# A change to a kernel

A Trainium2 kernel in raw Bass. Each change is traced through the code before it is run; then its result is given, and at the end why.

## The inputs

From the reference program:

~~~python
kernel_name = 'mk_lm_tower_d1_tok_ids1024_r4_a6d61a'
~~~

The reference program's inputs, by name, type and shape:

~~~text
x: int32 [8, 256]
L0_tok_emb: float32 [8000, 256]
L0_tok_pos_emb: float32 [1024, 256]
L0_tok_A_diag: float32 [4, 64]
L0_tok_B: float32 [4, 256, 64]
L0_tok_C: float32 [4, 64, 256]
L0_tok_D: float32 [4, 256, 256]
L0_tok_w1: float32 [4, 256, 1024]
L0_tok_b1: float32 [4, 1024]
L0_tok_w2: float32 [4, 1024, 256]
L0_tok_b2: float32 [4, 256]
L0_tok_ln1_s: float32 [4, 256]
L0_tok_ln1_b: float32 [4, 256]
L0_tok_ln2_s: float32 [4, 256]
L0_tok_ln2_b: float32 [4, 256]
L0_tok_lnf_s: float32 [256]
L0_tok_lnf_b: float32 [256]
L0_attn_Wq: float32 [256, 256]
L0_attn_Wk: float32 [256, 256]
L0_attn_Wv: float32 [256, 256]
L0_attn_Wo: float32 [256, 256]
L0_attn_gamma: float32 [16]
L0_ffn_wqkv: float32 [2, 256, 1536]
L0_ffn_q_scale: float32 [2, 64]
L0_ffn_k_scale: float32 [2, 64]
L0_ffn_wo: float32 [2, 512, 256]
L0_ffn_ln_g: float32 [2, 256]
L0_ffn_ln_b: float32 [2, 256]
L0_ffn_w1: float32 [2, 256, 1364]
L0_ffn_b1: float32 [2, 1364]
L0_ffn_w2: float32 [2, 682, 256]
L0_ffn_b2: float32 [2, 256]
~~~

## The kernel

This version passes the check below. Parts that the changes do not touch are left out, as marked.

~~~python
import concourse.bass as bass
from concourse import mybir
from contextlib import ExitStack
import numpy as np
F32 = mybir.dt.float32
F32R = mybir.dt.float32r
I32 = mybir.dt.int32
U32 = mybir.dt.uint32
ALU = mybir.AluOpType
ACT = mybir.ActivationFunctionType
AX = mybir.AxisListType
ds = bass.ds
P = 128
NT = 16
GT = 4
GTOK = GT * P
NG = NT // GT
D = 256
DC = D // P
EPS = 1e-5
def reach(eng, sem, value, sem2=None, value2=None):
# ... lines 22 to 25 left out
    eng.wait_ge(sem, 1)
    eng.wait_ge(sem, value)
    if sem2 is not None:
        eng.wait_ge(sem2, value2)
def attention_raw(raw):
    return (raw[:, 0:DC * 3 * D].rearrange("p (c n) -> p c n", c=DC),
            raw[:, DC * 3 * D:DC * 3 * D + 4 * D].rearrange("p (q n) -> p q n", q=4))
def tower_phase(nc, sems, X, dram, raw, wa):
    L, S, F = 4, 64, 1024
# ... lines 35 to 41 stand in the diff
        def sem(name):
            sems.append(nc.alloc_semaphore("t_" + name))
            return sems[-1]
        raw_b = sb("raw_b", [P, DC, S])
        raw_c = sb("raw_c", [P, D])
        raw_d = sb("raw_d", [P, DC, D])
        raw_1 = sb("raw_1", [P, DC, F])
        raw_2 = sb("raw_2", [P, FC, D])
        b_cat = sb("b_cat", [P, DC, 2 * S], F32R)
        c_hi = sb("c_hi", [P, D], F32R)
        c_top = sb("c_top", [P, D], F32R)
        c_cat = sb("c_cat", [P, D], F32R)
        top = sb("top", [P, D])
        d_hi = sb("d_hi", [P, DC, D], F32R)
        d_lo = sb("d_lo", [P, DC, D], F32R)
        w1_hi = sb("w1_hi", [P, DC, F], F32R)
        w1_lo = sb("w1_lo", [P, DC, F], F32R)
        w2_hi = sb("w2_hi", [P, FC, D], F32R)
        w2_lo = sb("w2_lo", [P, FC, D], F32R)
        ln_all = sb("ln_all", [P, 4, L * DC])
        ln_cur = sb("ln_cur", [P, 4, DC])
# ... lines 63 to 69 stand in the diff
        neghalf = sb("neghalf", [P, GT])
        ids = sb("ids", [P, NT], I32)
        idm = sb("idm", [P, NT])
        idf = sb("idf", [P, NT])
        idx = sb("idx", [P, NT], U32)
        pos = sb("pos", [P, 2, D])
        ident = sb("ident", [P, P])
        st = [sb(f"st{k}", [P, GT, 6]) for k in (1, 2)]
        mv = [sb(f"mv{k}", [P, GT, 2]) for k in (1, 2)]
        ve = [sb(f"ve{k}", [P, GT]) for k in (1, 2)]
        rs = [sb(f"rs{k}", [P, GT]) for k in (1, 2)]
        xn = [sb(f"xn{k}", [P, GT, D]) for k in (1, 2)]
        nf = [sb(f"nf{k}", [P, DC, GTOK]) for k in (1, 2)]
        nh = [sb(f"nh{k}", [P, DC, GTOK], F32R) for k in (1, 2)]
        nl = [sb(f"nl{k}", [P, DC, GTOK], F32R) for k in (1, 2)]
        hs = sb("hs", [P, GTOK])
        hs_hi = sb("hs_hi", [P, GTOK], F32R)
        hs_cat = sb("hs_cat", [P, GTOK], F32R)
        gf = sb("gf", [P, 2, GTOK])
        g_hi = sb("g_hi", [P, 4, GTOK], F32R)
        g_lo = sb("g_lo", [P, 4, GTOK], F32R)
        def bank(name, n=1):
            return ctx.enter_context(nc.psum_tensor("t_" + name, [P, n, 512], F32))
        ps_t = bank("ps_t", 2)
        ps_u = bank("ps_u")
        ps_f = bank("ps_f", 2)
# ... lines 96 to 101 stand in the diff
        w1_h, w1_split, w2_h, w2_split = sem("w1_h"), sem("w1_split"), sem("w2_h"), sem("w2_split")
        cur_ready = sem("cur_ready")
        x_ready, xb_ready, xy_ready = sem("x_ready"), sem("xb_ready"), sem("xy_ready")
        st_done = [sem(f"st_done{k}") for k in (1, 2)]
        mv_done = [sem(f"mv_done{k}") for k in (1, 2)]
        ve_done = [sem(f"ve_done{k}") for k in (1, 2)]
        rs_done = [sem(f"rs_done{k}") for k in (1, 2)]
        xn_ready = [sem(f"xn_ready{k}") for k in (1, 2)]
        t_full = [sem(f"t_full{k}") for k in (1, 2)]
        nf_done = [sem(f"nf_done{k}") for k in (1, 2)]
        n_split = [sem(f"n_split{k}") for k in (1, 2)]
        pf_free = sem("pf_free")
        u_full, scanned, hs_hi_done, hs_twin, hs_split = sem("u_full"), sem("scanned"), sem("hs_hi_done"), sem("hs_twin"), sem("hs_split")
        y_full, f_full = sem("y_full"), sem("f_full")
        g_hi_done, g_split, g_used = sem("g_hi_done"), sem("g_split"), sem("g_used")
        raw_w, raw_o = attention_raw(raw)
        wa_raw, wa_zero, wa_h, wa_l = sem("wa_raw"), sem("wa_zero"), sem("wa_h"), sem("wa_l")
        wa_parts = [(wa[0][:, c, :], wa[1][:, c, :], raw_w[:, c, :]) for c in range(DC)]
        wa_parts += [(wa[2][:, 2 * c:2 * c + 2, :], wa[3][:, 2 * c:2 * c + 2, :], raw_o[:, 2 * c:2 * c + 2, :]) for c in range(2)]
        def tiles(g):
            return range(GT * g, GT * g + GT)
        block = ctx.enter_context(nc.Block())
        def front_parts(eng, l):
            eng.tensor_copy(b_cat[:, :, 0:S], raw_b[:, :, :])
            eng.tensor_copy(c_hi[:, :], raw_c[:, :])
            eng.tensor_tensor(c_top[:, :], raw_c[:, :], top[:, :], ALU.mult)
            eng.tensor_copy(d_hi[:, :, :], raw_d[:, :, :]).then_inc(front_hi, 1)
            eng.wait_ge(front_hi, l + 1)
            eng.tensor_tensor(b_cat[:, :, S:2 * S], raw_b[:, :, :], b_cat[:, :, 0:S].bitcast(F32), ALU.subtract)
            eng.tensor_tensor(c_cat[:, :], raw_c[:, :], c_top[:, :].bitcast(F32), ALU.subtract)
            eng.tensor_tensor(d_lo[:, :, :], raw_d[:, :, :], d_hi[:, :, :].bitcast(F32), ALU.subtract).then_inc(front_split, 1)
        def num(l, g):
            return l * STEPS + g
        def after(l, g, k):
            return (l + (g + k) // STEPS, (g + k) % STEPS)
# ... lines 137 to 143 stand in the diff
                sp.dma_start(raw_b[:, :, :], dram["L0_tok_B"][l].rearrange("(c p) s -> p c s", p=P)).then_inc(raw_front, 16)
# ... lines 145 to 150 stand in the diff
                if l >= 1:
# ... lines 152 to 157 stand in the diff
                    wo = dram["L0_attn_Wo"].rearrange("(q j d) n -> j d q n", j=4, d=16)
                    for j in range(4):
                        sp.dma_start(raw_o[32 * j:32 * j + 16, :, :], wo[j]).then_inc(wa_raw, 16)
        @block.tensor
        def _(pe):
            def transposes(k, l, g):
                n = num(l, g)
                pe.wait_ge(xn_ready[k], n + 1)
                if k == 0:
                    pe.wait_ge(nf_done[1], n * DC + 1)
                for c in range(DC):
                    for t in range(GT):
                        mm = pe.transpose(ps_t[:, c, t * P:(t + 1) * P], xn[k][:, t, c * P:(c + 1) * P], ident[:, :])
                mm.then_inc(t_full[k], 1)
            def state_in(l, g):
                n = num(l, g)
                if g == 0:
                    pe.wait_ge(front_split, l + 1)
                pe.wait_ge(n_split[0], n * 2 + 2)
                pe.wait_ge(scanned, n + 1)
                for c in range(DC):
# ... lines 179 to 184 stand in the diff
                pe.wait_ge(hs_twin, n + 1)
                for t in range(GT):
                    tok = slice(t * P, (t + 1) * P)
                    out = ps_t[:, t // 2, (t % 2) * D:(t % 2 + 1) * D]
                    passes = [(nh[0][:, c, tok], w[:, c, :]) for c in range(DC) for w in (d_hi, d_lo)]
                    passes += [(nl[0][:, c, tok], d_hi[:, c, :]) for c in range(DC)]
                    passes += [(hs_hi[:, tok], c_hi[:, :]), (hs_cat[:, tok], c_cat[:, :])]
                    for i, (a, w) in enumerate(passes):
                        mm = pe.matmul(out, a, w, start=(t % 2 == 0 and i == 0),
                                       stop=(t % 2 == 1 and i == len(passes) - 1), skip_group_check=True)
                mm.then_inc(y_full, 1)
            def hidden(l, g, j):
# ... lines 197 to 199 left out
                if j == 0:
                    pe.wait_ge(n_split[1], n * 2 + 2)
                pe.wait_ge(pf_free, n * FC + j + 1)
                col = slice(j * P, (j + 1) * P)
                for c in range(DC):
                    pe.matmul(ps_f[:, j % 2, :], w1_hi[:, c, col], nh[1][:, c, :], start=(c == 0), stop=False)
                    pe.matmul(ps_f[:, j % 2, :], w1_lo[:, c, col], nh[1][:, c, :], start=False, stop=False)
                    mm = pe.matmul(ps_f[:, j % 2, :], w1_hi[:, c, col], nl[1][:, c, :], start=False, stop=(c == DC - 1))
                mm.then_inc(f_full, 1)
            def output(l, g, j):
# ... lines 210 to 212 left out
                if j == 0:
                    pe.wait_ge(x_ready, n + NG)
                pe.wait_ge(g_split, n * FC + j + 3)
                for t in range(GT):
                    tok = slice(t * P, (t + 1) * P)
                    out = ps_o[:, t // 2, (t % 2) * D:(t % 2 + 1) * D]
                    pe.matmul(out, g_hi[:, j % 4, tok], w2_hi[:, j, :], start=(j == 0 and t % 2 == 0), stop=False, skip_group_check=True)
                    pe.matmul(out, g_hi[:, j % 4, tok], w2_lo[:, j, :], start=False, stop=False, skip_group_check=True)
                    mm = pe.matmul(out, g_lo[:, j % 4, tok], w2_hi[:, j, :], start=False,
                                   stop=(j == FC - 1 and t % 2 == 1), skip_group_check=True)
                mm.then_inc(g_used, 1)
            def step(l, g, front):
# ... lines 225 to 229 left out
                for j in range(2, FC):
                    hidden(l, g, j)
                    if front and j == 3:
                        state_in(*nx)
                    if front and j == 4:
                        state_out(*nx)
                    if front and j == FC - 1:
                        transposes(1, *nx)
                    output(l, g, j - 2)
                output(l, g, FC - 2)
                output(l, g, FC - 1)
            for s in (t_full[0], t_full[1], nf_done[0], nf_done[1], scanned):
# ... lines 242 to 250 stand in the diff
                    step(l, g, True)
            for g in range(STEPS):
                step(L - 1, g, g < STEPS - 1)
        @block.scalar
        def _(act):
            def spread(k, l, g):
                n = num(l, g)
                act.wait_ge(t_full[k], n + 2)
                for c in range(DC):
                    s = ln_cur[:, 2 * k, c:c + 1]
                    b = ln_cur[:, 2 * k + 1, c:c + 1]
                    act.activation(nf[k][:, c, :], ps_t[:, c, :], ACT.Identity, bias=b, scale=s)
                    ins = act.activation(nh[k][:, c, :], ps_t[:, c, :], ACT.Identity, bias=b, scale=s)
                    ins.then_inc(nf_done[k], 1)
            def state_hi(l, g):
                act.wait_ge(scanned, num(l, g) + 2)
                act.activation(hs_hi[:, :], hs[:, :], ACT.Copy).then_inc(hs_hi_done, 1)
                act.activation(hs_cat[0:S, :], hs[0:S, :], ACT.Copy).then_inc(hs_twin, 1)
            def gelu(l, g, j):
# ... lines 270 to 273 left out
                act.activation(gf[:, j % 2, :], ps_f[:, j % 2, :], ACT.Gelu, bias=fb_cur[:, j:j + 1]).then_inc(pf_free, 1)
                act.wait_ge(pf_free, n + 3)
                act.activation(g_hi[:, j % 4, :], gf[:, j % 2, :], ACT.Copy).then_inc(g_hi_done, 1)
            def take_ln(l, count):
                act.activation(ln_cur[:, :, :], ln_all[:, :, ds(l * DC, DC)], ACT.Copy).then_inc(cur_ready, 1)
                act.wait_ge(cur_ready, count)
            def take_fb(l, count):
                act.activation(fb_cur[:, :], fb_all[:, ds(l * FC, FC)], ACT.Copy).then_inc(cur_ready, 1)
                act.wait_ge(cur_ready, count)
            def w1_hi_part(l, j, used):
# ... lines 284 to 286 left out
                act.activation(w1_hi[:, :, j * P:(j + 1) * P], raw_1[:, :, j * P:(j + 1) * P], ACT.Copy).then_inc(w1_h, 1)
            def w2_hi_part(l, j, used):
# ... lines 289 to 291 left out
                act.activation(w2_hi[:, j, :], raw_2[:, j, :], ACT.Copy).then_inc(w2_h, 1)
            def step(l, g, front):
# ... lines 294 to 299 left out
                if prep:
                    act.wait_ge(nf_done[1], num(l, g) * DC + DC + 1)
                    take_ln(l + 1, l * 2 + 3)
                for j in range(FC):
                    gelu(l, g, j)
                    if front and j == 1:
                        spread(0, *nx)
                    if front and j == 3:
                        state_hi(*nx)
                    if prep:
                        w1_hi_part(l + 1, j, n + j + 1)
                        if j >= 3:
                            w2_hi_part(l + 1, j - 3, n + 4 + j - 2)
                if front:
                    spread(1, *nx)
                if prep:
                    for j in range(FC - 3, FC):
                        w2_hi_part(l + 1, j, n + 4 + j + 1)
# ... lines 318 to 341 stand in the diff
            for g in range(STEPS):
                step(L - 1, g, g < STEPS - 1)
        @block.vector
        def _(dve):
            def grp(g):
                return X[:, GT * g:GT * g + GT, :]
            def stats(k, l, g):
                n = num(l, g)
                if k == 0:
                    reach(dve, x_ready, n + 1)
                else:
                    reach(dve, xy_ready, n + 1)
                for t in range(GT):
                    ins = dve.bn_stats(st[k][:, t, :], X[:, GT * g + t, :])
                ins.then_inc(st_done[k], 1)
                reach(dve, st_done[k], n + 1)
                for t in range(GT):
                    ins = dve.bn_aggr(mv[k][:, t, :], st[k][:, t, :])
                ins.then_inc(mv_done[k], 1)
                dve.wait_ge(mv_done[k], n + 1)
                dve.tensor_scalar(ve[k][:, :], mv[k][:, :, 1], EPS, None, ALU.add).then_inc(ve_done[k], 1)
            def norm(k, l, g):
                n = num(l, g)
                dve.wait_ge(rs_done[k], n + 1)
                dve.wait_ge(t_full[k], n + 1)
                for t in range(GT):
                    ins = dve.tensor_scalar(xn[k][:, t, :], X[:, GT * g + t, :], mv[k][:, t, 0:1], rs[k][:, t:t + 1],
                                            ALU.subtract, ALU.mult)
                ins.then_inc(xn_ready[k], 1)
            def spread_lo(k, l, g):
                n = num(l, g)
                for c in range(DC):
                    dve.wait_ge(nf_done[k], n * DC + c + 2)
                    dve.tensor_tensor(nl[k][:, c, :], nf[k][:, c, :], nh[k][:, c, :].bitcast(F32),
                                      ALU.subtract).then_inc(n_split[k], 1)
            def scan(l, g):
                n = num(l, g)
                dve.wait_ge(u_full, n + 1)
                dve.tensor_tensor_scan(hs[:, :], decay[:, :], ps_u[:, 0, :], 0.0, ALU.mult, ALU.add).then_inc(scanned, 1)
            def state_lo(l, g):
                n = num(l, g)
                dve.wait_ge(hs_hi_done, n + 1)
                dve.tensor_tensor(hs_cat[S:2 * S, :], hs[0:S, :], hs_hi[0:S, :].bitcast(F32), ALU.subtract).then_inc(hs_split, 1)
            def add_state(l, g):
                n = num(l, g)
                dve.wait_ge(y_full, n + 1)
# ... lines 388 to 391 left out
            def gelu_lo(l, g, j):
                n = num(l, g) * FC + j
                dve.wait_ge(g_hi_done, n + 1)
                dve.tensor_tensor(g_lo[:, j % 4, :], gf[:, j % 2, :], g_hi[:, j % 4, :].bitcast(F32),
                                  ALU.subtract).then_inc(g_split, 1)
            def add_output(l, g):
# ... lines 398 to 403 left out
                ins.then_inc(x_ready, 1)
            def set_decay(l, count):
                dve.tensor_scalar(decay[:, :], keep[:, :], a_all[:, ds(l, 1)], None, ALU.mult).then_inc(s_decay, 1)
                dve.wait_ge(s_decay, count)
            def step(l, g, front, ahead):
# ... lines 409 to 429 left out
                if ahead:
                    stats(0, *n2)
                gelu_lo(l, g, 7)
                if front:
                    spread_lo(1, *nx)
# ... lines 435 to 438 left out
            dve.tensor_scalar(idm[:, :], ids[:, :], 0.0, float(V), ALU.is_lt, ALU.mult).then_inc(s_idm, 1)
            dve.wait_ge(s_idm, 1)
            dve.tensor_tensor(idf[:, :], ids[:, :], idm[:, :], ALU.add).then_inc(s_idf, 1)
            dve.wait_ge(s_idf, 1)
            dve.tensor_scalar(idx[:, :], idf[:, :], 0.0, float(V - 1), ALU.max, ALU.min).then_inc(s_idx, 1)
# ... lines 444 to 447 left out
            dve.memset(top[0:S, :], 1.0)
            dve.memset(top[S:2 * S, :], 0.0).then_inc(s_keep, 1)
            dve.wait_ge(s_keep, 4)
            dve.wait_ge(raw_front, 64)
            front_parts(dve, 0)
            dve.wait_ge(s_pos, 16)
            def add_positions(g):
                dve.wait_ge(s_gather[g], 16 * GT)
                for h in range(2):
# ... lines 457 to 479 stand in the diff
            for g in range(STEPS):
                step(L - 1, g, g < STEPS - 1, g < STEPS - 2)
        @block.gpsimd
        def _(pool):
            def rstd(k, l, g):
                pool.wait_ge(ve_done[k], num(l, g) + 1)
                pool.tensor_tensor(rs[k][:, :], ve[k][:, :], neghalf[:, :], ALU.pow).then_inc(rs_done[k], 1)
            def add_bias(l, g):
                reach(pool, xn_ready[1], num(l, g) + 1)
                for t in tiles(g):
                    ins = pool.tensor_tensor(X[:, t, :], X[:, t, :], b2_all[:, ds(l * D, D)], ALU.add)
                ins.then_inc(xb_ready, 1)
            def split_front(l):
                pool.wait_ge(raw_front, l * 64 + 64)
                reach(pool, y_full, l * STEPS)
                front_parts(pool, l)
            def w1_lo_part(l, j):
                pool.wait_ge(w1_h, l * FC + j + 1)
                col = slice(j * P, (j + 1) * P)
                pool.tensor_tensor(w1_lo[:, :, col], raw_1[:, :, col], w1_hi[:, :, col].bitcast(F32), ALU.subtract).then_inc(w1_split, 1)
            def w2_lo_part(l, j):
                pool.wait_ge(w2_h, l * FC + j + 1)
                pool.tensor_tensor(w2_lo[:, j, :], raw_2[:, j, :], w2_hi[:, j, :].bitcast(F32), ALU.subtract).then_inc(w2_split, 1)
            def step(l, g, front, ahead):
                nx, n2 = after(l, g, 1), after(l, g, 2)
                prep = front and g == STEPS - 1
                if prep:
                    for j in range(4):
                        w1_lo_part(l + 1, j)
                if front and g == STEPS - 2 and ahead:
                    split_front(l + 1)
                if front:
                    rstd(1, *nx)
                    add_bias(*nx)
                if ahead:
                    rstd(0, *n2)
                if prep:
                    for j in range(4, FC):
                        w1_lo_part(l + 1, j)
                    for j in range(FC):
                        w2_lo_part(l + 1, j)
                if isinstance(l, int):
                    pool.wait_ge(wa_h, g + 1)
                    hi, lo, whole = wa_parts[g]
# ... lines 524 to 548 stand in the diff
                for g in range(STEPS):
                    step(l, g, True, True)
            for g in range(STEPS):
                step(L - 1, g, g < STEPS - 1, g < STEPS - 2)
def attention_phase(nc, sems, X, dram, wa, out, raw, qkv):
    H, HD = 16, 16
    ROW = 64
    HP = H // 2
    QUAD, HQ = 4, H // 4
# ... lines 558 to 560 left out
    STOK = ST * P
    SCORES = 3 * P
    BANKS = 4
    SLOTS = 8
    VECS = 3
# ... lines 566 to 568 left out
    with ExitStack() as ctx:
        def sb(name, shape, dt=F32):
            return ctx.enter_context(nc.sbuf_tensor("a_" + name, shape, dt))
        def sem(name):
            sems.append(nc.alloc_semaphore("a_" + name))
            return sems[-1]
# ... lines 575 to 580 left out
        ident = sb("ident", [P, P])
        st = [sb(f"st{k}", [P, ST, 6]) for k in range(2)]
        mv = [sb(f"mv{k}", [P, ST, 2]) for k in range(2)]
        ve = [sb(f"ve{k}", [P, ST]) for k in range(2)]
        rs = [sb(f"rs{k}", [P, ST]) for k in range(2)]
        xn = [sb(f"xn{k}", [P, ST, D]) for k in range(2)]
        nh = sb("nh", [P, DC, STOK], F32R)
        nl = sb("nl", [P, DC, STOK], F32R)
# ... lines 589 to 600 left out
        s_vec, s_ident, s_gsc, s_half, s_pad, s_stored = (sem(x) for x in ("vec", "ident", "gsc", "half", "pad", "stored"))
        s_qkv, qkv_h = sem("qkv"), sem("qkv_h")
        st_done, mv_done, ve_done, rs_done, xn_ready = ([sem(f"{x}{k}") for k in range(2)] for x in ("st", "mv", "ve", "rs", "xn"))
        h_mul, h_ready = sem("h_mul"), sem("h_ready")
        t_full, nh_done, n_split = sem("t_full"), sem("nh_done"), sem("n_split")
        qk_full, v_full, sq_done, q_hi, k_hi, qk_read, v_done = (sem(x) for x in ("qk_full", "v_full", "sq_done", "q_hi", "k_hi", "qk_read", "v_done"))
        nrm_done, nrm_hi, stacked, qs_full, ks_full, qt_done = (sem(x) for x in ("nrm", "nrm_hi", "stacked", "qs_full", "ks_full", "qt_done"))
        kt_done = [sem(f"kt_done{t}") for t in range(ST)]
        d_full, relu_done, exp_done, masked, pv_done = (sem(x) for x in ("d_full", "relu", "exp", "masked", "pv"))
        ot_h, ot_split, y_full, y_added = sem("ot_h"), sem("ot_split"), sem("y_full"), sem("y_added")
# ... lines 611 to 619 left out
        def _(sp):
            sp.dma_start(fs[:, :], dram["L0_tok_lnf_s"].rearrange("(a d) -> a d", a=1).broadcast_to([P, D])).then_inc(s_vec, 16)
            sp.dma_start(fb[:, :], dram["L0_tok_lnf_b"].rearrange("(a d) -> a d", a=1).broadcast_to([P, D])).then_inc(s_vec, 16)
            sp.dma_start(gam[:, :], dram["L0_attn_gamma"].rearrange("(a d) -> a d", a=1).broadcast_to([P, H])).then_inc(s_vec, 16)
            sp.dma_start(raw[:, :].rearrange("p (c n) -> p c n", c=DC), dram["L0_ffn_wqkv"][0].rearrange("(c p) n -> p c n", p=P)).then_inc(s_qkv, 16)
            for s in range(M - 2):
                sp.wait_ge(y_added, s + 1)
                sp.dma_start(out.rearrange("s (t p) d -> p (s t) d", p=P)[:, ST * s:ST * s + ST, :], X[:, ST * s:ST * s + ST, :]).then_inc(s_stored, 16)
            sp.wait_ge(s_stored, 16 * (M - 2))
        @block.tensor
        def _(pe):
            def turn_x(s, b):
# ... lines 632 to 635 left out
                mm.then_inc(t_full, 1)
            def project(t, dst, lo, hi, full):
                tok = slice(t * P, (t + 1) * P)
# ... lines 639 to 683 left out
            def project_out(s, b):
                pe.wait_ge(ot_split, 2 * s + 2)
                for t in range(ST):
                    dst = ps[:, 2 * b, t * D:(t + 1) * D]
                    tok = slice(t * P, (t + 1) * P)
# ... lines 689 to 692 left out
                mm.then_inc(y_full, 1)
            def half(h):
                a, b, c, d = h, h - 1, h - 2, h - 3
                if real(b):
                    if real(c):
                        pe.wait_ge(relu_done, 8 * c + 2)
                    else:
                        pe.wait_ge(n_split, b + 1)
# ... lines 701 to 733 left out
                if real(c):
                    if real(a):
                        pe.wait_ge(n_split, a + 1)
# ... lines 737 to 771 left out
                if real(b):
                    if real(c):
                        pe.wait_ge(relu_done, 8 * c + 7)
                    else:
                        pe.wait_ge(n_split, a + 1)
# ... lines 777 to 779 left out
                if real(a):
# ... lines 781 to 784 left out
                    pe.wait_ge(n_split, a + 1)
# ... lines 786 to 797 left out
            pe.wait_ge(s_ident, 2)
# ... lines 799 to 802 left out
        def _(act):
            def spread(s, b):
                act.wait_ge(t_full, s + 1)
                if s:
                    act.wait_ge(v_full, 2 * s)
                act.activation(nh[:, :, :].rearrange("p c t -> p (c t)"), ps[:, 2 * b, :], ACT.Copy).then_inc(nh_done, 1)
# ... lines 809 to 813 left out
            def query_hi(s, t, b):
# ... lines 815 to 819 left out
                act.activation(qs[t][:, :, HD:2 * HD], q, ACT.Copy).then_inc(q_hi, 1)
            def key_hi(s, t, b):
# ... lines 822 to 826 left out
                act.activation(ks[t][:, :, 2 * HD:3 * HD], k, ACT.Copy, scale=-2.0).then_inc(k_hi, 1)
            def keep_values(s, t, b):
# ... lines 829 to 831 left out
                act.activation(v[:, s % 2 * ST + t, :, 0:HD], ps[:, 2 * b, 0:D].rearrange("p (h d) -> p h d", h=H), ACT.Copy).then_inc(v_done, 1)
            def turned_q(s, t, b):
# ... lines 834 to 836 left out
                tok = slice((2 * (s % 2) + t) * P, (2 * (s % 2) + t + 1) * P)
                act.activation(qt[:, :, tok], ps[:, 2 * b:2 * b + 2, :].rearrange("p b (h t) -> p (b h) t", t=P), ACT.Copy).then_inc(qt_done, 1)
            def turned_k(s, t, b):
# ... lines 840 to 842 left out
                tok = slice((2 * (s % 2) + t) * P, (2 * (s % 2) + t + 1) * P)
                act.activation(kt[:, :, tok], ps[:, 2 * b:2 * b + 2, :].rearrange("p b (h t) -> p (b h) t", t=P), ACT.Copy).then_inc(kt_done[t], 1)
# ... lines 845 to 855 left out
            def output_hi(s, k, b):
                act.wait_ge(pv_done, NQUAD * s + 2 * k + 2)
                if s:
                    act.wait_ge(y_full, s)
                act.activation(ot_hi[:, 2 * k:2 * k + 2, :].rearrange("p q t -> p (q t)"), ps[:, 2 * b + k, :], ACT.Copy).then_inc(ot_h, 1)
            def qkv_first(k):
                act.wait_ge(s_qkv, 16)
                act.activation(qkv_part(qkv[0], k), qkv_raw(k), ACT.Copy).then_inc(qkv_h, 1)
# ... lines 864 to 904 left out
        def _(dve):
            def norm_stats(s, k):
# ... lines 907 to 910 left out
                ins.then_inc(st_done[k], 1)
                dve.wait_ge(st_done[k], s + 1)
# ... lines 913 to 916 left out
                ins.then_inc(mv_done[k], 1)
                dve.wait_ge(mv_done[k], s + 1)
                dve.tensor_scalar(ve[k][:, :], mv[k][:, :, 1], EPS, None, ALU.add).then_inc(ve_done[k], 1)
            def norm_apply(s, k):
                dve.wait_ge(rs_done[k], s + 1)
                if s:
                    dve.wait_ge(t_full if k else h_mul, s)
# ... lines 924 to 926 left out
            def split_x(s, b):
                dve.wait_ge(nh_done, s + 1)
                dve.tensor_tensor(nl[:, :, :].rearrange("p c t -> p (c t)"), ps[:, 2 * b, :], nh[:, :, :].rearrange("p c t -> p (c t)").bitcast(F32),
                                  ALU.subtract).then_inc(n_split, 1)
            def norms(s, t):
# ... lines 932 to 934 left out
                dve.tensor_reduce(nrm[t][:, :], sq[t][:, :].rearrange("p (h d) -> p h d", d=HD), AX.X, ALU.add).then_inc(nrm_done, 1)
            def stack(s, t, b):
# ... lines 937 to 949 left out
                dve.scalar_tensor_tensor(ks[t][:, :, HD:2 * HD], k, -2.0, ks[t][:, :, 0:HD].bitcast(F32), ALU.mult, ALU.subtract).then_inc(qk_read, 1)
# ... lines 951 to 953 left out
                dve.tensor_tensor(ks[t][:, :, 3 * HD + 3:3 * HD + 4], nrm[t][:, H:2 * H].unsqueeze(2),
                                  ks[t][:, :, 3 * HD + 2:3 * HD + 3].bitcast(F32), ALU.subtract).then_inc(stacked, 1)
            def turned_k(s, t, b):
# ... lines 957 to 959 left out
                tok = slice((2 * (s % 2) + t) * P, (2 * (s % 2) + t + 1) * P)
                dve.tensor_copy(kt[:, :, tok], ps[:, 2 * b:2 * b + 2, :].rearrange("p b (h t) -> p (b h) t", t=P)).then_inc(kt_done[t], 1)
# ... lines 962 to 968 left out
            def output_lo(s, k, b):
                dve.wait_ge(ot_h, 2 * s + k + 1)
                dve.tensor_tensor(ot_lo[:, 2 * k:2 * k + 2, :].rearrange("p q t -> p (q t)"), ps[:, 2 * b + k, :],
                                  ot_hi[:, 2 * k:2 * k + 2, :].rearrange("p q t -> p (q t)").bitcast(F32), ALU.subtract).then_inc(ot_split, 1)
            def add_output(s, b):
                dve.wait_ge(y_full, s + 1)
                x2 = X[:, ST * s:ST * s + ST, :].rearrange("p t d -> p (t d)")
                dve.tensor_tensor(x2, ps[:, 2 * b, :], x2, ALU.add).then_inc(y_added, 1)
# ... lines 977 to 984 left out
            def scale_gamma():
                dve.wait_ge(s_vec, 16 * VECS)
# ... lines 987 to 1035 left out
        def _(pool):
            def rstd(s, k):
                pool.wait_ge(ve_done[k], s + 1)
                pool.tensor_tensor(rs[k][:, :], ve[k][:, :], neghalf[:, :], ALU.pow).then_inc(rs_done[k], 1)
# ... lines 1040 to 1048 left out
            def mask(s, c):
# ... lines 1050 to 1052 left out
                pool.affine_select(out=diag, in_=diag, compare_op=ALU.is_gt, fill=zero, base=0,
                                   pattern=[[0, 2], [0, 2], [-1, P]], channel_multiplier=1).then_inc(masked, 1)
# ... lines 1055 to 1083 left out
            pool.affine_select(out=ident[:, :], in_=ident[:, :], compare_op=ALU.not_equal, fill=1.0, base=0,
                               pattern=[[-1, P]], channel_multiplier=1).then_inc(s_ident, 1)
# ... lines 1086 to 1090 left out
def constants():
# ... lines 1092 to 1096 left out
    base = ((half + f(0.4 * HD3)) / f(1.4 * HD3)).astype(f)
    power = ((t - f(n // 2)) / f(WINDOW // 2)).astype(f)
    scale = np.power(base[None, :].astype(np.float64), power[:, None])
    scale = np.concatenate([scale, scale], axis=-1)
# ... lines 1101 to 1103 left out
def window_phase(nc, sems, X, dram, out, raw, qkv):
    L, H, HD, INNER, HID = 2, HEADS3, HD3, HEADS3 * HD3, 682
    FC = -(-HID // P)
# ... lines 1107 to 1110 left out
    STOK = ST * P
    NSQ = NT // ST
    M = L * NSQ
    NU = H // 2
    SLOTS = 6
# ... lines 1116 to 1119 left out
    with ExitStack() as ctx:
        def sb(name, shape, dt=F32):
            return ctx.enter_context(nc.sbuf_tensor("w_" + name, shape, dt))
        def sem(name):
            sems.append(nc.alloc_semaphore("w_" + name))
            return sems[-1]
        def bank(name, n=1):
            return ctx.enter_context(nc.psum_tensor("w_" + name, [P, n, 512], F32))
# ... lines 1128 to 1138 left out
        ln_all = sb("ln_all", [P, 2, L * DC])
        b1_all = sb("b1_all", [P, L, 2, FC])
        b2_all = sb("b2_all", [P, L * D])
        tab = sb("tab", [P, L, 4, 2, HD])
        neghalf = sb("neghalf", [P, GT])
        ident = sb("ident", [P, P])
# ... lines 1145 to 1149 left out
        st = sb("st", [P, 2, ST, 2, 6])
        mv = sb("mv", [P, ST, 2])
        ve = sb("ve", [P, ST])
# ... lines 1153 to 1158 left out
        nh = sb("nh", [P, DC, STOK], F32R)
        nl = sb("nl", [P, DC, STOK], F32R)
# ... lines 1161 to 1181 left out
        nf = gate[:, 0:DC, :]
# ... lines 1183 to 1195 left out
        S = {x: sem(x) for x in names.split()}
# ... lines 1197 to 1298 left out
        def _(pe):
# ... lines 1300 to 1308 left out
            def project(m, t, i, b, full):
                tok = slice(t * P, (t + 1) * P)
# ... lines 1311 to 1360 left out
            def project_out(o, b):
# ... lines 1362 to 1364 left out
                for t in range(ST):
                    dst = ring[:, b, t * D:(t + 1) * D]
                    tok = slice(o % 2 * STOK + t * P, o % 2 * STOK + (t + 1) * P)
# ... lines 1368 to 1391 left out
            def hidden_out(f, j, b):
# ... lines 1393 to 1395 left out
                for t in range(ST):
                    tok = slice(t * P, (t + 1) * P)
# ... lines 1398 to 1556 left out
        def _(act):
# ... lines 1558 to 1579 left out
            def spread(m, b):
                act.wait_ge(S["t1_full"], m + 1)
                if m:
                    act.wait_ge(S["v_full"], 2 * m)
                act.activation(ah[:, 0, :], ring[:, b, 0:STOK], ACT.Copy)
                act.activation(ah[:, 1, 1:STOK], ring[:, b, STOK:2 * STOK - 1], ACT.Copy).then_inc(S["ah_done"], 1)
# ... lines 1586 to 1600 left out
            def turned(n, t, i, b):
# ... lines 1602 to 1605 left out
                tok = slice(n % 2 * STOK + t * P, n % 2 * STOK + (t + 1) * P)
                act.activation(dst[:, :, tok], ring[:, b, :].rearrange("p (c t) -> p c t", t=P), ACT.Copy).then_inc(S["kt_done" if i else "qt_done"], 1)
            def probabilities(k):
                act.wait_ge(S["sm_done"], k + 1)
                act.activation(pr[:, k % SLOTS, 0:P], pr[:, k % SLOTS, 0:P], ACT.Exp, scale=-1.0,
                               bias=mx[:, k % (2 * H), 0:1], accum_out=rsum[:, k % SLOTS, 0:1])
                act.activation(pr[:, k % SLOTS, P:SC], pr[:, k % SLOTS, P:SC], ACT.Exp, scale=-1.0,
                               bias=mx[:, k % (2 * H), 1:2], accum_out=rsum[:, k % SLOTS, 1:2]).then_inc(S["p_done"], 1)
# ... lines 1614 to 1636 left out
            def gelu(f, j, b):
# ... lines 1638 to 1640 left out
                act.activation(gate[:, j, :], ring[:, b, j % 2 * STOK:(j % 2 + 1) * STOK], ACT.Gelu,
                               bias=b1_all[:, f // NSQ, 1, j:j + 1]).then_inc(S["gelu_done"], 1)
# ... lines 1643 to 1854 left out
                dve.tensor_scalar(ve[:, :], mv[:, :, 1], EPS, None, ALU.add).then_inc(S["ve"], 1)
# ... lines 1856 to 2000 left out
        def _(pool):
# ... lines 2002 to 2031 left out
            def rstd(f):
                pool.wait_ge(S["ve"], f + 1)
                if f:
                    pool.wait_ge(S["xn"], f)
                pool.tensor_tensor(rs[:, :], ve[:, :], neghalf[:, 0:ST], ALU.pow).then_inc(S["rs"], 1)
            def add_bias(f):
# ... lines 2038 to 2040 left out
                b2 = b2_all[:, l * D:(l + 1) * D].unsqueeze(1).broadcast_to([P, ST, D])
# ... lines 2042 to 2104 left out
            pool.affine_select(out=ident[:, :], in_=ident[:, :], compare_op=ALU.not_equal, fill=1.0, base=0,
                               pattern=[[-1, P]], channel_multiplier=1).then_inc(S["ident"], 1)
# ... lines 2107 to 2115 left out
def program(nc, dram, out, phases=3):
# ... lines 2117 to 2121 left out
    with ExitStack() as ctx:
        ctx.enter_context(nc.allow_non_contiguous_dma(reason="short vectors, loaded once"))
        X = ctx.enter_context(nc.sbuf_tensor("X", [P, NT, D], F32))
# ... lines 2125 to 2145 left out
def kernel(**inputs):
# ... lines 2147 to 2149 left out
    arrays, dram = {}, {}
    for name, a in {**{n: inputs[n] for n in _INS}, **constants()}.items():
        a = np.ascontiguousarray(a)
        arrays[f"in_{name}"] = a
        dram[name] = nc.dram_tensor(f"in_{name}", a.shape, mybir.dt.from_np(a.dtype), kind="ExternalInput").ap()
# ... lines 2155 to 2157 left out
~~~

## The check

Each version is built for the chip and then run in the instruction-level simulator with its race detector on. The run must end, and the outputs must be finite and agree with the reference within bounds. A version can fail by a data race, a semaphore race, a deadlock, NaN or inf, wrong values, a read of memory that it has not written, or a refusal by the build. The simulator fills memory that was never written with NaN and refuses most reads of bytes that still belong to an earlier tile.

## Change 1, to the kernel above

~~~diff
--- before.py
+++ after.py
@@ -35,7 +35,9 @@
     FC = F // P
     V = dram["L0_tok_emb"].shape[0]
     STEPS = NG
-    VECS = 8
+    VECS = 7
+    NLN, NFB = 4 * L * DC, L * FC
+    NVEC = NLN + NFB + L
     with ExitStack() as ctx:
         def sb(name, shape, dt=F32):
             return ctx.enter_context(nc.sbuf_tensor("t_" + name, shape, dt))
@@ -63,7 +65,7 @@
         fb_all = sb("fb_all", [P, L * FC])
         fb_cur = sb("fb_cur", [P, FC])
         b2_all = sb("b2_all", [P, L * D])
-        a_raw = sb("a_raw", [P, L])
+        vec = sb("vec", [P, P])
         a_all = sb("a_all", [P, L])
         keep = sb("keep", [P, GTOK])
         decay = sb("decay", [P, GTOK])
@@ -96,6 +98,8 @@
         ps_o = bank("ps_o", 2)
         s_ids, s_idm, s_idf, s_idx = sem("ids"), sem("idm"), sem("idf"), sem("idx")
         s_vec, s_pos, s_gather = sem("vec"), sem("pos"), [sem(f"gather{g}") for g in range(NG)]
+        s_tile0 = [sem(f"tile0_{t}") for t in range(GT)]
+        s_b2, vec_full, vec_read, x0_added, nf_first = sem("b2"), sem("vec_full"), sem("vec_read"), sem("x0_added"), sem("nf_first")
         s_ident, s_keep, s_decay, s_sig = sem("ident"), sem("keep"), sem("decay"), sem("sig")
         raw_front, raw_w1, raw_w2 = sem("raw_front"), sem("raw_w1"), sem("raw_w2")
         front_hi, front_split = sem("front_hi"), sem("front_split")
@@ -137,7 +141,6 @@
         @block.sync
         def _(sp):
             sp.dma_start(ids[:, :], dram["x"].rearrange("s (t p) -> p (s t)", p=P)).then_inc(s_ids, 16)
-            sp.dma_start(pos[:, :, :], dram["L0_tok_pos_emb"][0:2 * P, :].rearrange("(t p) d -> p t d", p=P)).then_inc(s_pos, 16)
             for l in range(L):
                 if l >= 1:
                     sp.wait_ge(front_split, l)
@@ -145,6 +148,10 @@
                 sp.dma_start(raw_c[0:S, :], dram["L0_tok_C"][l]).then_inc(raw_front, 16)
                 sp.dma_start(raw_c[S:2 * S, :], dram["L0_tok_C"][l]).then_inc(raw_front, 16)
                 sp.dma_start(raw_d[:, :, :], dram["L0_tok_D"][l].rearrange("(c p) s -> p c s", p=P)).then_inc(raw_front, 16)
+                if l == 0:
+                    sp.dma_start(pos[:, :, :], dram["L0_tok_pos_emb"][0:2 * P, :].rearrange("(t p) d -> p t d", p=P)).then_inc(s_pos, 16)
+                    for t in range(GT):
+                        sp.wait_ge(s_tile0[t], 16)
                 if l >= 1:
                     sp.wait_ge(w1_split, FC * l)
                 sp.dma_start(raw_1[:, :, :], dram["L0_tok_w1"][l].rearrange("(c p) s -> p c s", p=P)).then_inc(raw_w1, 16)
@@ -152,6 +159,8 @@
                     sp.wait_ge(w2_split, FC * l)
                 sp.dma_start(raw_2[:, :, :], dram["L0_tok_w2"][l].rearrange("(c p) s -> p c s", p=P)).then_inc(raw_w2, 16)
                 if l == 0:
+                    sp.dma_start(b2_all[:, :], dram["L0_tok_b2"].rearrange("(a l) d -> a (l d)", a=1).broadcast_to([P, L * D])).then_inc(s_b2, 16)
+                    sp.wait_ge(s_gather[NG - 1], 16 * GT)
                     for i, name in enumerate(("L0_attn_Wq", "L0_attn_Wk", "L0_attn_Wv")):
                         sp.dma_start(raw_w[:, :, D * i:D * i + D], dram[name].rearrange("(c p) n -> p c n", p=P)).then_inc(wa_raw, 16)
                     sp.wait_ge(wa_zero, 1)
@@ -179,6 +188,23 @@
                     pe.matmul(ps_u[:, 0, :], b_cat[:, c, :], nh[0][:, c, :], start=(c == 0), stop=False, skip_group_check=True)
                     mm = pe.matmul(ps_u[0:S, 0, :], b_cat[:, c, 0:S], nl[0][:, c, :], start=False, stop=(c == DC - 1), skip_group_check=True)
                 mm.then_inc(u_full, 1)
+            def direct_first():
+                for t in range(GT):
+                    tok = slice(t * P, (t + 1) * P)
+                    out = ps_t[:, t // 2, (t % 2) * D:(t % 2 + 1) * D]
+                    passes = [(nh[0][:, c, tok], w[:, c, :]) for c in range(DC) for w in (d_hi, d_lo)]
+                    passes += [(nl[0][:, c, tok], d_hi[:, c, :]) for c in range(DC)]
+                    for i, (a, w) in enumerate(passes):
+                        pe.matmul(out, a, w, start=(t % 2 == 0 and i == 0), stop=False, skip_group_check=True)
+            def state_first():
+                pe.wait_ge(hs_split, 1)
+                pe.wait_ge(hs_twin, 1)
+                for t in range(GT):
+                    tok = slice(t * P, (t + 1) * P)
+                    out = ps_t[:, t // 2, (t % 2) * D:(t % 2 + 1) * D]
+                    pe.matmul(out, hs_hi[:, tok], c_hi[:, :], start=False, stop=False, skip_group_check=True)
+                    mm = pe.matmul(out, hs_cat[:, tok], c_cat[:, :], start=False, stop=(t % 2 == 1), skip_group_check=True)
+                mm.then_inc(y_full, 1)
             def state_out(l, g):
                 n = num(l, g)
                 pe.wait_ge(hs_split, n + 1)
@@ -242,9 +268,12 @@
                 pe.sem_inc(s, 1)
             pe.sem_inc(pf_free, 2)
             pe.wait_ge(s_ident, 2)
+            pe.wait_ge(s_vec, 16 * VECS)
+            pe.transpose(ps_o[:, 0, 0:NVEC], vec[0:NVEC, :], ident[0:NVEC, 0:NVEC]).then_inc(vec_full, 1)
             transposes(0, 0, 0)
             state_in(0, 0)
-            state_out(0, 0)
+            direct_first()
+            state_first()
             transposes(1, 0, 0)
             with pe.Fori(0, L - 1) as l:
                 for g in range(STEPS):
@@ -318,24 +347,32 @@
                 if isinstance(l, int):
                     act.wait_ge(wa_raw, 16 * 7)
                     act.activation(wa_parts[g][0], wa_parts[g][2], ACT.Copy).then_inc(wa_h, 1)
+            def spread_hi(k):
+                act.wait_ge(t_full[k], 2)
+                for c in range(DC):
+                    act.activation(nh[k][:, c, :], ps_t[:, c, :], ACT.Identity, bias=ln_cur[:, 2 * k + 1, c:c + 1],
+                                   scale=ln_cur[:, 2 * k, c:c + 1]).then_inc(nf_done[k], 1)
             for k, name in enumerate(("L0_tok_ln1_s", "L0_tok_ln1_b", "L0_tok_ln2_s", "L0_tok_ln2_b")):
-                act.dma_start(ln_all[:, k, :], dram[name].rearrange("l (c p) -> p (l c)", p=P)).then_inc(s_vec, 16)
-            act.dma_start(a_raw[0:S, :], dram["L0_tok_A_diag"].rearrange("l s -> s l")).then_inc(s_vec, 16)
-            act.dma_start(a_raw[S:2 * S, :], dram["L0_tok_A_diag"].rearrange("l s -> s l")).then_inc(s_vec, 16)
-            act.dma_start(fb_all[:, :], dram["L0_tok_b1"].rearrange("l (c p) -> p (l c)", p=P)).then_inc(s_vec, 16)
-            act.dma_start(b2_all[:, :], dram["L0_tok_b2"].rearrange("(a l) d -> a (l d)", a=1).broadcast_to([P, L * D])).then_inc(s_vec, 16)
+                act.dma_start(vec[k * L * DC:(k + 1) * L * DC, :], dram[name].rearrange("l (c p) -> (l c) p", p=P)).then_inc(s_vec, 16)
+            for h in range(2):
+                act.dma_start(vec[NLN + NFB:NVEC, h * S:(h + 1) * S], dram["L0_tok_A_diag"]).then_inc(s_vec, 16)
+            act.dma_start(vec[NLN:NLN + NFB, :], dram["L0_tok_b1"].rearrange("l (c p) -> (l c) p", p=P)).then_inc(s_vec, 16)
             act.sem_inc(g_used, 4)
             act.sem_inc(g_split, 2)
-            act.wait_ge(s_vec, 16 * VECS)
-            act.activation(a_all[:, :], a_raw[:, :], ACT.Sigmoid).then_inc(s_sig, 1)
-            take_ln(0, 1)
-            spread(0, 0, 0)
+            act.wait_ge(vec_full, 1)
+            act.activation(a_all[:, :], ps_o[:, 0, NLN + NFB:NVEC], ACT.Sigmoid).then_inc(s_sig, 1)
+            act.activation(ln_cur[:, :, :], ps_o[:, 0, 0:NLN].rearrange("p (k m) -> p k m", k=4)[:, :, 0:DC], ACT.Copy).then_inc(cur_ready, 1)
+            act.activation(ln_all[:, :, :], ps_o[:, 0, 0:NLN].rearrange("p (k m) -> p k m", k=4), ACT.Copy).then_inc(vec_read, 1)
+            act.activation(fb_all[:, :], ps_o[:, 0, NLN:NLN + NFB], ACT.Copy).then_inc(vec_read, 1)
+            act.wait_ge(cur_ready, 1)
+            spread_hi(0)
             for j in range(FC):
                 w1_hi_part(0, j, None)
             state_hi(0, 0)
-            spread(1, 0, 0)
             for j in range(FC):
                 w2_hi_part(0, j, None)
+            spread_hi(1)
+            act.wait_ge(vec_read, 2)
             with act.Fori(0, L - 1) as l:
                 for g in range(STEPS):
                     step(l, g, True)
@@ -457,23 +494,54 @@
                     x2 = X[:, GT * g + 2 * h:GT * g + 2 * h + 2, :]
                     ins = dve.tensor_tensor(x2, x2, pos[:, :, :], ALU.add)
                 ins.then_inc(x_ready, 1)
-            add_positions(0)
-            stats(0, 0, 0)
+            def add_tile0(t):
+                dve.wait_ge(s_tile0[t], 16)
+                dve.tensor_tensor(X[:, t, :], X[:, t, :], pos[:, t % 2, :], ALU.add).then_inc(x_ready if t == GT - 1 else x0_added, 1)
+            def stats_tile0(t):
+                if t == GT - 1:
+                    dve.wait_ge(x_ready, 1)
+                else:
+                    dve.wait_ge(x0_added, t + 1)
+                return dve.bn_stats(st[0][:, t, :], X[:, t, :])
+            def aggregate0():
+                dve.wait_ge(st_done[0], 1)
+                for t in range(GT):
+                    ins = dve.bn_aggr(mv[0][:, t, :], st[0][:, t, :])
+                ins.then_inc(mv_done[0], 1)
+                dve.wait_ge(mv_done[0], 1)
+                dve.tensor_scalar(ve[0][:, :], mv[0][:, :, 1], EPS, None, ALU.add).then_inc(ve_done[0], 1)
+            def spread_first(k):
+                dve.wait_ge(cur_ready, 1)
+                dve.wait_ge(t_full[k], 2)
+                for c in range(DC):
+                    dve.tensor_scalar(nf[k][:, c, :], ps_t[:, c, :], ln_cur[:, 2 * k, c:c + 1], ln_cur[:, 2 * k + 1, c:c + 1],
+                                      ALU.mult, ALU.add).then_inc(nf_first, 1)
+                dve.wait_ge(nf_first, DC * k + DC)
+                spread_lo(k, 0, 0)
+            add_tile0(0)
+            add_tile0(1)
+            stats_tile0(0)
+            add_tile0(2)
+            stats_tile0(1)
+            add_tile0(3)
+            stats_tile0(2)
+            stats_tile0(3).then_inc(st_done[0], 1)
+            aggregate0()
             norm(0, 0, 0)
             dve.wait_ge(s_sig, 1)
             set_decay(0, 1)
-            spread_lo(0, 0, 0)
+            spread_first(0)
             add_positions(1)
             scan(0, 0)
             state_lo(0, 0)
-            add_positions(2)
-            add_positions(3)
             add_state(0, 0)
             stats(1, 0, 0)
             norm(1, 0, 0)
             stats(0, 0, 1)
+            spread_first(1)
             norm(0, 0, 1)
-            spread_lo(1, 0, 0)
+            add_positions(2)
+            add_positions(3)
             with dve.Fori(0, L - 1) as l:
                 for g in range(STEPS):
                     step(l, g, True, True)
@@ -524,25 +592,27 @@
                     pool.tensor_tensor(lo, whole, hi.bitcast(F32), ALU.subtract).then_inc(wa_l, 1)
             pool.memset(ident[:, :], 0.0).then_inc(s_ident, 1)
             pool.memset(raw_o[:, :, :], 0.0).then_inc(wa_zero, 1)
+            pool.wait_ge(s_ident, 1)
+            pool.affine_select(out=ident[:, :], in_=ident[:, :], compare_op=ALU.not_equal, fill=1.0, base=0,
+                               pattern=[[-1, P]], channel_multiplier=1).then_inc(s_ident, 1)
             def gather(t):
                 pool.indirect_dma_start(X[:, t, :], None, dram["L0_tok_emb"][:, :],
-                                        bass.IndirectOffsetOnAxis(ap=idx[:, t:t + 1], axis=0)).then_inc(s_gather[t // GT], 16)
+                                        bass.IndirectOffsetOnAxis(ap=idx[:, t:t + 1], axis=0)).then_inc(s_tile0[t] if t < GT else s_gather[t // GT], 16)
             pool.wait_ge(s_idx, 1)
             for t in range(2 * GT):
                 gather(t)
-            pool.wait_ge(s_ident, 1)
-            pool.affine_select(out=ident[:, :], in_=ident[:, :], compare_op=ALU.not_equal, fill=1.0, base=0,
-                               pattern=[[-1, P]], channel_multiplier=1).then_inc(s_ident, 1)
             pool.wait_ge(s_keep, 4)
             rstd(0, 0, 0)
             for t in range(2 * GT, NT):
                 gather(t)
-            for j in range(FC):
+            for j in range(FC // 2):
                 w1_lo_part(0, j)
             rstd(1, 0, 0)
-            pool.wait_ge(s_vec, 16 * VECS)
+            for j in range(FC // 2, FC):
+                w1_lo_part(0, j)
+            rstd(0, 0, 1)
+            pool.wait_ge(s_b2, 16)
             add_bias(0, 0)
-            rstd(0, 0, 1)
             for j in range(FC):
                 w2_lo_part(0, j)
             with pool.Fori(0, L - 1) as l:
~~~

### Trace

1. Hunks in order.
 - Constants: VECS 8→7, NLN=4·4·2=32, NFB=4·8=32, NVEC=68.
 - `a_raw` [P,4] becomes `vec` [P,128].
 - New semaphores: `s_tile0` (4), `s_b2`, `vec_full`, `vec_read`, `x0_added`, `nf_first`.
 - SP: the `pos` load moves behind the front loads. Waits on `s_tile0` come before `raw_1`, the `b2_all` load comes to SP, and a wait on `s_gather[3]` precedes the attention weights.
 - PE: `direct_first`, `state_first`, and a transpose of `vec` into `ps_o` bank 0.
 - ACT: row loads into `vec`, reads of `ps_o`, `spread_hi`.
 - DVE: per-tile adds and stats, `spread_first`, reordered prologue.
 - Pool: earlier ident, per-tile gather semaphores, reordered `rstd`/`add_bias`.

2. Is `vec` wholly written before its read? Rows k·8..k·8+8 for k=0..3 cover 0–31, `b1` covers 32–63, and `A_diag` covers 64–67 with columns 0–63 and 64–127. That is 4+2+1=7 DMAs, 7·16=112, and PE does `pe.wait_ge(s_vec, 16 * VECS)` = 112. The transpose reads only `vec[0:NVEC, :]`; rows 68–127 stay unread. The input is [68,128], the identity [68,68] and the output [128,68] F32 in one bank, a legal form.

3. Do the transposed columns match the old layouts? Row k·8+l·2+c becomes column k·8+(l c), which is `ln_all[:, k, (l c)]`. `fb_all` takes columns 32–63 and `a_all` 64–67, where partition p holds A[l, p mod 64], as the two halves of `a_raw` did. `ln_cur` takes m=0:2, which is layer 0. The values agree.

4. Ident on Pool: memset, `wait_ge(s_ident, 1)`, affine_select, then 2; PE waits for 2. Only the position moved.

5. Could PE write `ps_o` again while ACT still reads it? The first `output` waits on `g_split` ≥ 3. ACT gives 2, so a `gelu_lo` is needed, which needs `g_hi` from ACT after `act.wait_ge(vec_read, 2)`. The two earlier reads finish ahead through `s_sig` and `cur_ready`, which DVE awaits. This chain orders the write.

6. `cur_ready`: one increment for layer 0, as `take_ln(0, 1)` gave, so later counts hold. `take_fb` and `take_ln` read `fb_all`/`ln_all` after the `vec_read` wait.

7. DVE tiles. `x0_added` gets tiles 0, 1, 2; stats of t waits t+1. Increments come from one engine, and the Trainium skill calls VectorE's queue strict FIFO, so the count names the tile. Tile 3 raises `x_ready` to 1, which `stats_tile0(3)` awaits. The last bn_stats raises `st_done[0]` to 1; `aggregate0` waits, then `mv_done`, `ve_done`. Each gather in group 0 has its own semaphore at 16, so no count mixes two DMAs. `s_gather[0]` loses its increments, and its printed waiter `add_positions(0)` is removed.

8. `spread_first(0)`: DVE waits `cur_ready` 1 and `t_full[0]` 2 (preset 1 plus `transposes(0,0,0)`). It writes `nf[0]` twice and waits `nf_first` 2; for k=1 it waits 4. Then `spread_lo` waits `nf_done[0]` 2 and 3 (preset 1 plus ACT's two), raising `n_split[0]` to 2. One PSUM input with SBUF scalar pointers is legal. DVE's rounding of the affine may differ from ACT's in the last bits; `nl` = `nf`−`nh` absorbs that.

9. May PE overwrite `ps_t` before DVE and ACT have read it? `state_in(0,0)` waits `n_split[0]` ≥ 2, raised only after both `nf_first` and `nf_done`; `direct_first` follows on PE. For k=1, the next `transposes(0,0,1)` waits `nf_done[1]` ≥ 3, which covers one ACT write of two and none of DVE's reads. It also waits `xn_ready[0]` ≥ 2, and `norm(0,0,1)` stands after `spread_first(1)` on DVE. There `nf_first` ≥ 4 and `spread_lo`'s `nf_done[1]` ≥ 3 have been awaited. The moved `norm` closes this.

10. ACT and DVE read the same `ps_t` bank side by side in `spread_hi` and `spread_first`; nothing orders these reads. The Trainium skill says that on silicon even read against read on one bank × quadrant raises `PSUM_COLLISION`. The two reads cannot change bytes, so as a memory hazard there is no writer. Whether the check's detector counts read pairs does not follow from the printed lines; this remains the open risk.

11. `direct_first`/`state_first` accumulation. Bank 0: t=0 i=0 has start, t=1 overwrites cleared bits elsewhere in the bank, bank 1 likewise at t=2. No later start intervenes, so `state_first` adds the two remaining passes of each tile onto set bits. The eight passes equal `state_out`'s. `d_hi`/`d_lo`/`c_*` are covered by `front_split` in `state_in`; `hs_split` and `hs_twin` are awaited at 1.

12. Deadlock walk. SP waits tile gathers; Pool gathers need `idx`, which needs only `ids`, SP's first DMA. DVE's earlier waits need `raw_front` and `pos`, both issued before SP stops. Pool `rstd(0,0,0)` needs `ve_done[0]` from the tile path. ACT's `w1_hi_part` needs `raw_1`, later than the tile waits but with no dependence back. DVE `norm(1,0,0)` needs Pool's `rstd(1)`, behind four `w1_lo_part`, which need four `w1_h`. All four come before `state_hi` on ACT. Nothing circles.

13. Further on: `add_positions(1)` makes `x_ready` 2 before `stats(0,0,1)`. Its `ve_done[0]`=2 feeds Pool `rstd(0,0,1)` before the `s_b2` wait. ACT reaches `spread_hi(1)` after `w2_hi_part`, needing `raw_2`, which SP has issued. SP's wait for `s_gather[3]`=64 needs gathers 12–15, issued after `rstd(0,0,0)`. `add_positions(2)`/`(3)` bring `x_ready` to 4 before the loop, meeting PE's `n + NG`. No cycle appears.

14. `b2_all`: `s_b2` 16 replaces Pool's `s_vec` wait, and later `add_bias` calls follow on Pool. `add_bias(0,0)` writes X group 0 only after `xn_ready[1]` ≥ 1, when DVE has read it. `nh[0]` is rewritten only after the next `t_full[0]`, issued behind `direct_first` on PE. Both are ordered.

15. The tensors grow by 496 bytes per partition and the semaphores by 9; no PSUM bank is added. The semaphore total cannot be formed with the window list left out.

16. Forecast: no unordered write, bad count or cycle was found. The riskiest new access is DVE's read of `ps_t` for k=1 against the next transposes, closed by `norm(0, 0, 1)` after `spread_first(1)` and PE's wait on `xn_ready`. The remaining doubt is the paired PSUM reads of step 10. A pass is expected.

Verdict before the run: it passes the check (chance of passing: 77 in 100).

### Result

The version failed with a data race.

~~~text
PsumBankConflict: PSUM bank conflict (core 0): Activation READ(t_ps_t) and the earlier DVE READ(t_ps_t) both use PSUM bank 0, partitions 0-31, and nothing orders them: the earlier instruction is DVE instruction #34 and engine Activation is only synchronized with DVE instructions through #32.
Prior Instruction I-2880 : DVE TensorScalarPtr wait:S[t_t_full1]>=2 out=[dt.float32@t_nf1_set:[[1024, 128], [1, 512]]] in=[dt.float32@t_ps_t_set:[[1024, 128], [1, 512]], dt.float32@t_ln_cur_set:[[8, 128], [1, 1]], dt.float32@t_ln_cur_set+2:[[8, 128], [1, 1]]] op0=AluOpType.mult reverse0=False op1=AluOpType.add reverse1=False apply_transpose=False is_tensor_scalar_addr=False is_scalar_tensor_tensor=False is_tensor_tensor_scan=False negate_second_output=False  update:S[t_nf_first]++1
Current Instruction I-2097 : ACT Activation wait:S[t_t_full1]>=2 out=[dt.float32r@t_nh1_set:[[1024, 128], [1, 512]]] in=[dt.float32@t_ps_t_set:[[1024, 128], [1, 512]], dt.float32@t_ln_cur_set+2:[[8, 128], [1, 1]], dt.float32@t_ln_cur_set:[[8, 128], [1, 1]], 0] func=ActivationFunctionType.Identity  update:S[t_nf_done1]++1
~~~

## Trying a fix

Step 10 found this pair: `spread_first(1)`'s `tensor_scalar` (I-2880, DVE #34) and `spread_hi(1)`'s ACT read (I-2097) both use bank 0 after `t_full[1]` ≥ 2. ACT knows DVE only through #32. Each bank needs one reader finished first, at k=0 too.

~~~diff
--- before.py
+++ after.py
@@ -515,4 +515,5 @@
                 dve.wait_ge(t_full[k], 2)
                 for c in range(DC):
+                    dve.wait_ge(nf_done[k], c + 2)
                     dve.tensor_scalar(nf[k][:, c, :], ps_t[:, c, :], ln_cur[:, 2 * k, c:c + 1], ln_cur[:, 2 * k + 1, c:c + 1],
                                       ALU.mult, ALU.add).then_inc(nf_first, 1)
~~~

`nf_done[k]` holds PE's preset 1 and rises by one with each ACT read of a bank, so `c + 2` puts DVE's read of bank c behind ACT's, for both k. `spread_lo` already awaits the same counts in the same place of the prologue, and ACT awaits nothing of DVE between `t_full` and these increments, so no cycle arises. No space or semaphore is added. The remaining risk is a later fault that the first one hid. Chance of passing: 87 in 100.

The patched version passed the check.

The run confirms that `dve.wait_ge(nf_done[k], c + 2)` orders the reads; the patched version was not run on a chip. It cures the fault and gives up the two engines' overlap on one bank: ACT may read bank 1 while DVE reads bank 0. The cause's "`spread_first(1)`" and "`spread_hi(1)`" are wrong: names count from 1, so `t_nf1`, `t_nh1` and `t_full1` are k=0, and the reported pair is that of `spread_first(0)` and `spread_hi(0)`. The loop mends both k; no run tested either alone.

## Why change 1 failed

The deciding rule, from the message and the Trainium skill's page on PSUM, is that two engines may not use one bank × quadrant unordered, two reads included. The passing kernel let ACT's `spread` alone do these reads; DVE's `spread_lo` touched SBUF only, after `nf_done`.

A chip would be exposed too: overlapping ScalarE and VectorE reads raise `PSUM_COLLISION` and mostly return wrong data. Whether these two overlap on silicon was not run.

The trace in hindsight. Step 10 cited the collision rule, then set it aside: "The two reads cannot change bytes, so as a memory hazard there is no writer." It treated the hazard as one of bytes, though the page it cited says colliding reads mostly return wrong data. It also left open whether the check counts read pairs; the run reports this pair as a data race. The printed waits were enough to see that the pair breaks the cited rule. Step 16 then forecast a pass over this open point.

Step 9 also miscounts. `transposes(0,0,1)` waits `nf_done[1]` ≥ 3; with the preset 1 that needs both of ACT's increments, not one of two. Its conclusion about DVE's reads still holds through `norm(0, 0, 1)`.

To carry over. When a change splits PSUM evacuation between ScalarE and VectorE, list the bank each one reads, and require a wait between them or disjoint banks or quadrants, even if neither writes.
